# A change to a kernel

A Trainium2 kernel in raw Bass. Each change is traced through the code before it is run; then its result is given, and at the end why.

## The inputs

From the reference program:

~~~python
kernel_name = 'mk_flamingo_gated_d1_seqx_r4_2958f5'
~~~

The reference program's inputs, by name, type and shape:

~~~text
x: float32 [16, 256, 256]
ctx_1024: float32 [16, 256, 256]
g_xattn: float32 [1]
g_ffn: float32 [1]
L0_xattn_igate_w: float32 [8, 768]
L0_xattn_igate_b: float32 [8]
L0_xattn_fgate_w: float32 [8, 768]
L0_xattn_fgate_b: float32 [8]
L0_xattn_ln_scale: float32 [256]
L0_ffn_gate_w: float32 [256, 8]
L0_ffn_ew1: float32 [8, 256, 512]
L0_ffn_ew2: float32 [8, 256, 512]
L0_ffn_ew3: float32 [8, 512, 256]
L0_ffn_sw1: float32 [256, 512]
L0_ffn_sw2: float32 [256, 512]
L0_ffn_sw3: float32 [512, 256]
~~~

## The kernel

This version passes the check below. Parts that the changes do not touch are left out, as marked.

~~~python
import math
from contextlib import ExitStack
import concourse.bass as bass
from concourse import mybir
F32 = mybir.dt.float32
F16 = mybir.dt.float16
BF16 = mybir.dt.bfloat16
I32 = mybir.dt.int32
U32 = mybir.dt.uint32
ALU = mybir.AluOpType
ACT = mybir.ActivationFunctionType
AX = mybir.AxisListType
P = 128
# ... lines 14 to 20 left out
def wait_from(eng, sem, value):
    if isinstance(value, int) and value <= 0:
        return
    eng.wait_ge(sem, value)
class Steps:
    def __init__(self, eng, sem, base=0):
        self.eng, self.sem, self.base, self.n = eng, sem, base, 0
# ... lines 28 to 37 left out
def looped(eng, unroll, first, end, step):
    with eng.Fori(0, (end - first) // unroll) as i:
        for u in range(unroll):
            step(unroll * i + (first + u), (first + u) % unroll, i + (first + u) // unroll)
def within(b, lag, batches):
    return not isinstance(b, int) or 0 <= b - lag < batches
def flamingo_block(nc, x, ctx_in, g_xattn, g_ffn, igate_w, igate_b, fgate_w, fgate_b, ln_scale,
                   gate_w, ew1, ew2, ew3, sw1, sw2, sw3, out):
    B, S, D = x.shape
    NH = igate_w.shape[0]
    DH = D // NH
    VW = DH + 1
    E = gate_w.shape[1]
    HID = ew1.shape[2]
    TPB = S // P
    TT = B * TPB
# ... lines 54 to 57 left out
    assert BH == P and DH == 32 and HID == 4 * P and TPB == 2
    QK_SCALE = DH ** -0.5
    HSIDE = TPB * (NH // 2) * (DH + 1)
    KH = HID // P
    PIECE = C * HID
    PIECES = 3 * (E + 1)
    TOP = 2
    NT = (TOP * TT * P + E * (P - 1)) // P
# ... lines 66 to 71 stand in the diff
            return stack.enter_context(nc.sbuf_tensor(name, shape, dt))
        def sem(name):
            return es.enter_context(nc.semaphore(name))
# ... lines 75 to 77 left out
        qk = nc.dram_tensor("qk_split", [B, 2, 2, NH, DH, S], F16, kind="Internal").ap()
        slots = nc.dram_tensor("slots", [FILL * (B - 2) * P, ROW // 2], U32, kind="Internal").ap()
        slots_h = slots.bitcast(F16)
        slots_k = slots.rearrange("(k p) w -> p k w", p=P)
        am = nc.dram_tensor("gate_parts", [3, 2, BH, S], BF16, kind="Internal").ap()
        ident = sb("ident", [P, P], F32)
        ident_h = sb("ident_h", [P, P], F16)
# ... lines 85 to 90 left out
        xr = xr_w[:].bitcast(F16)
        rg = sb("rg", [P, C, E], F32)
        rg16 = sb("rg16", [P, 2, C, E], F16)
        half = sb("half", [P, TT], F32)
# ... lines 95 to 103 left out
        early = ExitStack()
        with early:
            shared_pieces = sb("shared_pieces", [P, 3, 2, PIECE], F16, early)
# ... lines 107 to 112 left out
            ks = sb("ks", [P, 2, NH, S], F16, early)
            qs = sb("qs", [P, 2, NH, S], F16, early)
            a_rows = sb("a_rows", [P, 2, NH, S], BF16, early)
            m_rows = sb("m_rows", [P, 2, NH, S], BF16, early)
            loading = ExitStack()
            with loading:
# ... lines 119 to 122 left out
                gw = sb("gw", [P, 2, 2, C, 2 * NH], F16, loading)
                gw_tmp = sb("gw_tmp", [P, C, 2 * NH], F32, loading)
                split = sb("split", [P, 4, 2, 2, C, S], F16, loading)
                g_tok = sb("g_tok", [P, TPB, 2, BH], F32, loading)
                am32 = sb("am32", [P, 2, S], F32, loading)
                am_r = sb("am_r", [P, 2, S], F32, loading)
                am_p = sb("am_p", [P, 3, 2, S], BF16, loading)
            ones, zf, zt, lf, cs, nd, en_h = (xr_w[:, k, 0:S].bitcast(F32) for k in range(7))
# ... lines 131 to 142 left out
            xn = sb("xn", [P, 2, TPB, D], F32, early)
        w16 = sb("w16", [P, PIECES, 2, PIECE], F16)
        xt = sb("xt", [P, 4, 2 * C, P], F16)
        slot_xt = sb("slot_xt", [P, 4, 2 * C, P], F16)
        slot_i = sb("slot_i", [P, TOP, TT], U32)
        tile_e = sb("tile_e", [P, NT], I32)
# ... lines 149 to 186 stand in the diff
        hid_x = [turning[:, 2 + k].rearrange("p (c s) -> p c s", s=P) for k in range(2)]
        meta = xr_w[:, :, D:ROW // 2].bitcast(F32)
        gates_ps = ps[:, 4, :].rearrange("p (t g n) -> p t g n", t=TPB, g=2)
# ... lines 190 to 192 left out
        consts, pool_step, half_set = sem("consts"), sem("pool_step"), sem("half_set")
# ... lines 194 to 202 left out
        dve_step, x_stats_done, division, residual_added = (
            sem(n) for n in ("dve_step", "x_stats_done", "division", "residual_added"))
        heads_in = [sem(f"heads_in{u}") for u in range(2)]
        arg_ready, s_ready, decay_ready, c_ready, h_ready, h_read = (
            sem(n) for n in ("arg_ready", "s_ready", "decay_ready", "c_ready", "h_ready", "h_read"))
# ... lines 208 to 214 left out
        row_normal, row_hi, row_lo = sem("row_normal"), sem("row_hi"), sem("row_lo")
# ... lines 216 to 226 left out
        piece_hi, piece_lo = sem("piece_hi"), sem("piece_lo")
        up1, up2, silu, hid_ready, hid_hi, hid_lo, down_done = (
            sem(n) for n in ("up1", "up2", "silu", "hid_ready", "hid_hi", "hid_lo", "down_done"))
        y_ready, y_out = sem("y_ready"), sem("y_out")
# ... lines 231 to 233 left out
        def _(sp):
# ... lines 235 to 264 left out
            def load_piece(src, slot):
                sp.dma_start(stage[:, slot], src).then_inc(stage_in[slot], 16)
            def expert_piece(e, m):
                w, chunks = ((ew1, C), (ew2, C), (ew3, KH))[m]
                return w[at(e)].rearrange("e (c p) n -> p (e c) n", c=chunks)
            sw_pieces = [w.rearrange("(c p) n -> p c n", p=P) for w in (sw1, sw2, sw3)]
            for k in range(2):
                load_piece(sw_pieces[k], k)
# ... lines 273 to 277 left out
            def turn_rows(b, u):
                sp.wait_ge(row_lo, b + 1)
                if not isinstance(b, int) or b > 1:
                    sp.wait_ge(logits_done, TPB * (b - 1))
                sp.sem_inc(turn_order, 1)
                for t in range(TPB):
                    sp.dma_start_transpose(slot_xt[:, 2 * u + t],
                                           xr[:, at(TPB * b + t), 0:2 * D].rearrange("p o d -> p (o d)")
                                           ).then_inc(row_turned[2 * u + t], 16)
            def turn_pair(m, q, last_use=None):
                if not isinstance(m, int) or m > 1:
                    sp.wait_ge(up2, 2 * m - 2)
                    sp.sem_inc(turn_order, 1)
                for t in range(TPB):
                    sp.dma_start_transpose(xt[:, 2 * q + t],
                                           xr[:, at(TPB * m + t), 0:2 * D].rearrange("p o d -> p (o d)")
                                           ).then_inc(xt_in[2 * q + t], 16)
# ... lines 295 to 300 stand in the diff
                    load_piece(sw_pieces[2], 0)
                if 2 < b < 5:
                    sp.wait_ge(piece_lo, b - 1)
                    load_piece(expert_piece(0, b - 3), b % 2)
# ... lines 305 to 311 stand in the diff
            for b in range(B - 2, B):
# ... lines 313 to 332 stand in the diff
                wait_from(sp, up2, TT + k - 3)
                sp.sem_inc(turn_order, 1)
                sp.dma_start_transpose(slot_xt[:, u], slots_h[at(P * k, P), 0:2 * D]).then_inc(slot_xt_in[u], 16)
            def turn_hid(k, u):
                sp.wait_ge(hid_lo, TT + k + 1)
                sp.sem_inc(turn_order, 1)
                if not isinstance(k, int) or k > 1:
                    sp.wait_ge(down_done, TT + k - 1)
                sp.sem_inc(turn_order, 1)
# ... lines 342 to 353 stand in the diff
            for k in range(NT - 4, NT):
                turn_hid(k, k)
            for p in range(2):
                sp.wait_ge(added[p], 16 * ((NT + 1 - p) // 2))
        @block.gpsimd
        def _(pool):
            order = Steps(pool, pool_step)
            order.then(nc.gpsimd.memset(ident[:], 0.0))
            order.then(nc.gpsimd.affine_select(out=ident[:], in_=ident[:], compare_op=ALU.not_equal, fill=1.0,
# ... lines 363 to 365 left out
            order.then(nc.gpsimd.affine_select(out=causal[:], in_=causal[:], compare_op=ALU.is_ge, fill=MASKED,
# ... lines 367 to 370 left out
            order.then(nc.gpsimd.affine_select(out=earlier[:], in_=earlier[:], compare_op=ALU.is_ge, fill=0.0,
# ... lines 372 to 374 left out
            nc.gpsimd.iota(pad_row[:, D + E:D + E + 1].bitcast(I32), pattern=[[0, 1]], base=TT * P,
                           channel_multiplier=1).then_inc(pad_set, 1)
            order.then(nc.gpsimd.memset(meta, 0.0))
            nc.gpsimd.iota(xr_w[:, :, D + E:D + E + 1].bitcast(I32), pattern=[[P, TT], [0, 1]], base=0,
                           channel_multiplier=1).then_inc(meta_set, 1)
            nc.gpsimd.memset(eps[:], LN_EPS)
            nc.gpsimd.memset(half[:], -0.5).then_inc(half_set, 1)
# ... lines 382 to 390 left out
            def reciprocal_root(n, tiles):
                pool.wait_ge(var_ready, n)
                nc.gpsimd.tensor_tensor(rstd[:, tiles], small[:, 6, tiles], half[:, tiles], ALU.pow).then_inc(rstd_ready, 1)
# ... lines 394 to 397 left out
            def scale(b, slot):
# ... lines 399 to 402 left out
                nc.gpsimd.tensor_tensor(h_scale[:, slot], h_scale[:, slot], half[:, 0:TPB], ALU.pow).then_inc(h_std, 1)
                pool.wait_ge(h_std, b + 1)
                nc.gpsimd.tensor_tensor(h_shift[:, slot], h_shift[:, slot], h_scale[:, slot], ALU.mult).then_inc(h_rstd, 1)
            def residual(b, slot):
# ... lines 407 to 411 left out
                nc.gpsimd.tensor_tensor(x_n, x_n, h_n, ALU.add).then_inc(residual_added, 1)
            def x1_factors(b, slot):
# ... lines 414 to 418 left out
                nc.gpsimd.tensor_tensor(x1_scale[:, slot], x1_scale[:, slot], half[:, 0:TPB], ALU.pow).then_inc(x1_std, 1)
                pool.wait_ge(x1_std, b + 1)
                nc.gpsimd.tensor_tensor(x1_shift[:, slot], x1_shift[:, slot], x1_scale[:, slot], ALU.mult).then_inc(x1_rstd, 1)
            def row_low(b, slot):
                pool.wait_ge(row_hi, b + 1)
                rows = xr[:, at(TPB * b, TPB)]
                nc.gpsimd.tensor_tensor(rows[:, :, D:2 * D], xn[:, slot], rows[:, :, 0:D], ALU.subtract).then_inc(row_lo, 1)
# ... lines 426 to 436 left out
            looped(pool, 2, 4, B, finish)
            for b in range(B, B + 4):
                finish(b, b % 2, 0)
# ... lines 440 to 445 stand in the diff
            order.then(nc.gpsimd.iota(pairs_i[:], pattern=[[16, (NT + 1) // 2], [0, 2]], base=-16, channel_multiplier=0))
            order.then(nc.gpsimd.tensor_copy(pairs_f[:], pairs_i[:]))
            nc.gpsimd.memset(ones_t[:], 1.0).then_inc(numbers, 1)
# ... lines 449 to 452 left out
            for k in range(TOP):
# ... lines 454 to 459 left out
            def add_rows(k, u, i):
                pool.wait_ge(ye_ready, k + 1)
                if not isinstance(k, int) or k > 2:
                    earlier_adds = pool.value_load(adds_before[0:1, at(k)], min_val=16, max_val=16 * NT)
# ... lines 464 to 473 left out
            looped(pool, 4, 4, NT - 3, add_rows)
            for k in range(NT - 3, NT):
                add_rows(k, k % 4, k // 4)
        @block.scalar
        def _(act):
# ... lines 479 to 491 left out
            def high(b, u, i):
# ... lines 493 to 496 left out
                nc.scalar.activation(split[:, u % 4, 0, 0], ps[:, p], ACT.Copy).then_inc(hi_ready, 1)
                act.wait_ge(k_tr, b + 1)
                nc.scalar.activation(split[:, u % 4, 1, 0], ps[:, 2 + p], ACT.Copy).then_inc(hi_ready, 1)
                act.wait_ge(c_in[u], 16 * i + 16)
                nc.scalar.activation(v_ext[:, at(TPB * b, TPB), :, 0:DH],
                                     c_raw[:, u].rearrange("p t (h d) -> p t h d", h=NH), ACT.Copy).then_inc(v_ready, 1)
                if not isinstance(b, int) or b > 0:
# ... lines 504 to 522 left out
            def normal_rows(b, slot):
                act.wait_ge(x1_rstd, b + 1)
                wait_from(act, row_lo, b - 1)
                for t in range(TPB):
                    last = nc.scalar.activation(xn[:, slot, t], xs[:, at(TPB * b + t)].rearrange("p o d -> p (o d)"),
                                                ACT.Identity, bias=x1_shift[:, slot, t:t + 1],
                                                scale=x1_scale[:, slot, t:t + 1])
                last.then_inc(row_normal, 1)
                act.wait_ge(row_normal, b + 1)
                nc.scalar.activation(xr[:, at(TPB * b, TPB), 0:D], xn[:, slot], ACT.Copy).then_inc(row_hi, 1)
            def piece_high(k, slot, turn):
                act.wait_ge(stage_in[slot], 16 * turn + 16)
                piece = shared_pieces[:, k, 0] if isinstance(k, int) and k < 3 else w16[:, at(k), 0].rearrange(
                    "p o n -> p (o n)")
                nc.scalar.activation(piece, stage[:, slot], ACT.Copy, scale=W_SCALE).then_inc(piece_hi, 1)
            def decays_and_normal(b, u, i):
                for pair in range(NH // 2):
                    decays(NH // 2 * b + pair, pair % 2)
                    if pair == 1 and within(b, 4, B):
                        normal_rows(b - 4, u)
                    if pair == 2 and within(b, 2, B):
                        normal_heads(b - 2, u)
                if isinstance(b, int) and 1 <= b < 4:
                    piece_high(b - 1, (b - 1) % 2, (b - 1) // 2)
            for b in range(6):
                decays_and_normal(b, b % 2, 0)
            looped(act, 2, 6, B, decays_and_normal)
            def gate_silu(n, p):
# ... lines 551 to 560 stand in the diff
                e = act.value_load(tile_e[0:1, at(k)], min_val=0, max_val=E - 1)
                act.wait_ge(down_done, TT + k + 1)
                act.wait_ge(slot_meta_in[u], 16 * i + 16)
                if isinstance(k, int) and k == 0:
                    act.wait_ge(y_out, 16 * B)
                if not isinstance(k, int) or k > 1:
                    act.wait_ge(added[u % 2], 32 * i + 16 * (u // 2))
                nc.scalar.activation(y[:, u % 2], ps[:, 4 + u % 2, 0:D], ACT.Copy,
                                     scale=slot_meta[:, u, 0:E].bitcast(F32)[:, at(e)]).then_inc(ye_ready, 1)
                if ahead:
# ... lines 571 to 596 stand in the diff
                if not isinstance(k, int) or k > 1:
                    act.wait_ge(hid_turned[u % 2], 32 * i + 16 * (u // 2))
                nc.scalar.activation(hid_s[u % 2][:, 0:HID], hid[:], ACT.Copy).then_inc(hid_hi, 1)
            def expert_step(k, u, i):
                gate_silu(TT + k, u % 2)
                split_high(k, u, i)
                if not isinstance(k, int) or k > 1:
                    expert_y(k - 2, (u - 2) % 4, i if u > 1 else i - 1, True)
            act.wait_ge(piece_lo, PIECES)
            act.wait_ge(scattered, 16 * TOP * TT)
# ... lines 607 to 610 left out
            looped(act, 4, 4, NT - 3, expert_step)
            for k in range(NT - 3, NT):
                expert_step(k, k % 4, k // 4)
            for k in range(NT - 2, NT):
                expert_y(k, k % 4, k // 4, False)
        @block.vector
        def _(dve):
            order = Steps(dve, dve_step)
            def layer_stats(tiles):
# ... lines 620 to 622 left out
                nc.vector.tensor_tensor(s[:, 1], me, mo, ALU.subtract)
# ... lines 624 to 628 left out
            def gate_weights():
# ... lines 630 to 636 left out
                nc.vector.tensor_tensor(gw[:, :, 1], gw_sum[:], gw[:, :, 0], ALU.subtract).then_inc(gw_ready, 1)
# ... lines 638 to 642 left out
            for first, end in ((0, B // 2), (B // 2, B)):
                looped(dve, 4, first, end, x_stats)
# ... lines 645 to 648 left out
            def queries(b, u, i):
                p = u % 2
                wait_from(dve, q_tr, b - 1)
                for t in range(TPB):
                    n = TPB * b + t
                    last = nc.vector.tensor_scalar(qn[:, p, t], xs[:, at(n)].rearrange("p o d -> p (o d)"),
                                                   mean[:, at(n)], rstd[:, at(n)], ALU.subtract, ALU.mult)
                last.then_inc(qn_ready, 1)
            def low(b, u, i):
                p = u % 2
                for w in range(2):
                    dve.wait_ge(hi_ready, 2 * b + w + 1)
                    nc.vector.tensor_tensor(split[:, u, w, 1].rearrange("p c s -> p (c s)"), ps[:, 2 * w + p],
                                            split[:, u, w, 0].rearrange("p c s -> p (c s)"),
                                            ALU.subtract).then_inc(lo_ready, 1)
# ... lines 664 to 670 left out
            looped(dve, 4, 4, B - 4, queries_and_low)
# ... lines 672 to 684 left out
            ig, fg = ps[:, 5, 0:S], ps[:, 5, S:2 * S]
# ... lines 686 to 689 left out
            order.then(nc.vector.tensor_tensor(lf[:], zf[:], zt[:], ALU.subtract))
# ... lines 691 to 697 left out
            order.then(nc.vector.tensor_tensor(am32[:], am_r[:], am_p[:, 1], ALU.subtract))
# ... lines 699 to 701 left out
            nc.vector.tensor_scalar(en[:].rearrange("p t n -> p (t n)"), ps[:, 6, 0:S], DEN_EPS, None,
# ... lines 703 to 708 left out
            def mix(n, pair, j):
                q = pair % 2
                if j == 0:
                    dve.wait_ge(decay_ready, n + 1)
                    wait_from(dve, h_ready, n - 3)
# ... lines 714 to 716 left out
            def divide(b, slot, side, part):
# ... lines 718 to 720 left out
                if part == 0:
                    dve.wait_ge(h_ready, 2 * (m + 1))
# ... lines 723 to 732 left out
                else:
# ... lines 734 to 736 left out
                    if not isinstance(b, int) or b > 1:
                        dve.wait_ge(residual_added, b - 1)
# ... lines 739 to 750 left out
            def residual_stats(b, slot, t):
                if t == 0:
                    dve.wait_ge(residual_added, b + 1)
                    wait_from(dve, x1_mv_ready, b - 1)
                done = nc.vector.bn_stats(x1_bn[:, slot, t], xs[:, at(TPB * b + t)].rearrange("p o d -> p (o d)"))
                if t == TPB - 1:
                    done.then_inc(x1_stats, 1)
# ... lines 758 to 761 left out
            def piece_low(k, slot):
                dve.wait_ge(piece_hi, k + 1)
                w = shared_pieces[:, k] if isinstance(k, int) and k < 3 else w16[:, at(k)].rearrange("p o g n -> p (o g) n")
                nc.vector.scalar_tensor_tensor(w[:, 1], stage[:, slot], W_SCALE, w[:, 0], ALU.mult,
                                               ALU.subtract).then_inc(piece_lo, 1)
            def mix_and_finish(b, u, i):
                for k in range(NH):
                    if k == 1 and within(b, 2, B):
                        dve.wait_ge(h_read, 2 * (b - 1))
                    if k == 2 and within(b, 2, B):
                        dve.wait_ge(h_stats, b - 1)
                    if k == 7 and within(b, 3, B):
                        dve.wait_ge(x1_stats, b - 2)
                        wait_from(dve, x1_rstd, b - 4)
                    if within(b, 0, B):
                        mix(NH // 2 * b + k // 2, k // 2, k % 2)
                    if within(b, 1, B):
                        divide(b - 1, 1 - u, k // 4, k % 4)
                    if within(b, 2, B):
                        if k == 1:
                            head_stats(b - 2, u)
                        if k == 2:
                            head_mean_var(b - 2, u)
                    if within(b, 3, B):
                        if k == 3:
                            residual_stats(b - 3, 1 - u, 0)
                        if k == 5:
                            residual_stats(b - 3, 1 - u, 1)
                        if k == 7:
# ... lines 791 to 800 stand in the diff
            by_expert = lambda a: a.unsqueeze(1).broadcast_to([P, TT, E])
            def pick(k, values, best):
                order.then(nc.vector.tensor_reduce(top[:, best], values[:], AX.X, ALU.max))
                order.then(nc.vector.tensor_tensor(tmp[:], values[:], by_tile(top[:, best]), ALU.is_equal))
                order.then(nc.vector.tensor_tensor(tmp[:], tmp[:], by_expert(rev[:]), ALU.mult))
                order.then(nc.vector.tensor_reduce(top[:, 2], tmp[:], AX.X, ALU.max))
                order.then(nc.vector.tensor_tensor(hot[:, k], tmp[:], by_tile(top[:, 2]), ALU.is_equal))
            def read_logits():
                dve.wait_ge(logits_done, TT)
                dve.wait_ge(numbers, 1)
                lg_t = lg[:].rearrange("p (b t) e -> p b t e", t=TPB)
# ... lines 812 to 816 left out
            def first_choice():
                read_logits()
                pick(0, lg, 0)
                order.then(nc.vector.scalar_tensor_tensor(lg[:], hot[:, 0], -3e38, lg[:], ALU.mult, ALU.add))
            def second_choice():
                pick(1, lg, 1)
                nc.vector.tensor_tensor(hot_b[:], hot[:, 0], hot[:, 1], ALU.add).then_inc(hot_ready, 1)
                nc.vector.tensor_tensor(top[:, 3], top[:, 1], top[:, 0], ALU.subtract).then_inc(gap_ready, 1)
            def softmax_weights():
                dve.wait_ge(gap_exp, 1)
                order.then(nc.vector.tensor_scalar(top[:, 5], top[:, 4], 1.0, None, ALU.add))
                order.then(nc.vector.reciprocal(top[:, 6], top[:, 5]))
                order.then(nc.vector.tensor_scalar(top[:, 6], top[:, 6], gains[:, 1:2], None, ALU.mult))
                order.then(nc.vector.tensor_tensor(top[:, 7], top[:, 4], top[:, 6], ALU.mult))
            def expert_weights():
                order.then(nc.vector.tensor_tensor(tmp[:], hot[:, 0], by_tile(top[:, 6]), ALU.mult))
                order.then(nc.vector.tensor_tensor(pos[:], hot[:, 1], by_tile(top[:, 7]), ALU.mult))
                dve.wait_ge(meta_set, 1)
                nc.vector.tensor_tensor(meta[:, :, 0:E], tmp[:], pos[:], ALU.add).then_inc(meta_set, 1)
            def routing_ranks():
# ... lines 837 to 839 left out
                for e in range(E):
                    last = nc.vector.tensor_tensor_scan(cum[:, :, e], ones_t[:], totals[:, :, e], 0.0, ALU.mult, ALU.add)
                order.then(last)
                order.then(nc.vector.tensor_tensor(pos[:], cum[:], totals, ALU.subtract))
                order.then(nc.vector.tensor_tensor(pos[:], pos[:], before, ALU.add))
            def expert_starts():
                order.then(nc.vector.tensor_tensor(fill[:], cum[:, TT - 1, :].unsqueeze(2).broadcast_to([P, E, TT]),
                                                   thresh[:].unsqueeze(1).broadcast_to([P, E, TT]), ALU.is_gt))
                order.then(nc.vector.tensor_reduce(per_e[:, 0], fill[:], AX.X, ALU.add))
                order.then(nc.vector.tensor_tensor_scan(per_e[:, 1], ones_t[:, 0:E], per_e[:, 0], 0.0, ALU.mult, ALU.add))
                order.then(nc.vector.tensor_tensor(per_e[:, 2], per_e[:, 1], per_e[:, 0], ALU.subtract))
                order.then(nc.vector.tensor_scalar(per_e[:, 3], per_e[:, 2], float(P), None, ALU.mult))
                order.then(nc.vector.tensor_tensor(pos[:], pos[:], by_expert(per_e[:, 3]), ALU.add))
            def pick_slot(k):
                order.then(nc.vector.tensor_tensor(tmp[:], pos[:], hot[:, k], ALU.mult))
                order.then(nc.vector.tensor_reduce(slot_f[:, k], tmp[:], AX.X, ALU.add))
            def both_slots():
                pick_slot(0)
                pick_slot(1)
                nc.vector.tensor_copy(slot_i[:], slot_f[:]).then_inc(routed, 1)
            def routing_tiles():
                order.then(nc.vector.tensor_tensor(past[:], count_f[:].unsqueeze(2).broadcast_to([P, NT, E]),
                                                   per_e[:, 1].unsqueeze(1).broadcast_to([P, NT, E]), ALU.is_ge))
                order.then(nc.vector.tensor_reduce(tile_f[:], past[:], AX.X, ALU.add))
                order.then(nc.vector.tensor_scalar(tile_f[:], tile_f[:], float(E - 1), None, ALU.min))
                nc.vector.tensor_copy(tile_e[:], tile_f[:]).then_inc(routed, 1)
                order.then(nc.vector.tensor_tensor(past[:], past[:], per_e[:, 0].unsqueeze(1).broadcast_to([P, NT, E]),
                                                   ALU.mult))
                order.then(nc.vector.tensor_reduce(first_f[:, 0], past[:], AX.X, ALU.add))
                nc.vector.tensor_tensor(first_f[:, 1], first_f[:, 0], count_f[:], ALU.is_equal)
                order.then(nc.vector.tensor_scalar(first_f[:, 2], count_f[:], per_e[:, 1, E - 1:E], None, ALU.is_ge))
                order.then(nc.vector.tensor_tensor(first_f[:, 0], first_f[:, 1], first_f[:, 2], ALU.max))
                nc.vector.scalar_tensor_tensor(adds_before[:], first_f[:, 0], 16.0, pairs_f[:, 1:NT + 1], ALU.mult,
                                               ALU.add).then_inc(routed, 1)
            def hid_product(n, p):
                dve.wait_ge(silu, n + 1)
# ... lines 876 to 919 stand in the diff
                nc.vector.tensor_tensor(hid_s[u % 2][:, HID:2 * HID], hid[:], hid_s[u % 2][:, 0:HID],
                                        ALU.subtract).then_inc(hid_lo, 1)
# ... lines 922 to 929 stand in the diff
            for k in range(NT - 3, NT):
                expert_step(k, k % 4, k // 4)
        @block.tensor
        def _(pe):
# ... lines 934 to 949 left out
            def turn(b, u, i):
                p = u % 2
                wait_from(pe, lo_ready, 2 * b - 2)
                for done, src, bank in ((q_tr, qn[:, p], p), (k_tr, c_raw[:, u], 2 + p)):
# ... lines 954 to 957 left out
                    for t in range(TPB):
                        for c in range(C):
                            last = nc.tensor.transpose(ps[:, bank, S * c + P * t:S * c + P * (t + 1)],
                                                       src[:, t, P * c:P * (c + 1)], ident[:])
                    last.then_inc(done, 1)
                if not isinstance(b, int) or b > 0:
# ... lines 964 to 967 left out
            for g in range(2):
                for t in range(TPB):
                    last = nc.tensor.transpose(ps[:, 5, S * g + P * t:S * g + P * (t + 1)], g_tok[:, t, g, :], ident[:])
# ... lines 971 to 981 left out
            def exponents(b, u, turn, pair):
# ... lines 983 to 986 left out
                for j in range(2):
                    h = 2 * pair + j
                    bank = ps[:, 2 * q + j]
                    nc.tensor.matmul(bank[:, 0:S], a_rows[:, u, h, 0:P], m_rows[:, u, h, :], start=True, stop=False,
                                     skip_group_check=True)
                    nc.tensor.matmul(bank[:, S:S + P], a_rows[:, u, h, P:S], m_rows[:, u, h, P:S], start=False,
# ... lines 993 to 997 left out
            def scores(b, u, pair):
                n = NH // 2 * b + pair
                for j in range(2):
                    h = 2 * pair + j
                    wait_from(pe, c_ready, 2 * n - 1 + j)
                    nc.tensor.matmul(ps[:, 4 + j, 0:S], ks[:, u, h, 0:P], qs[:, u, h, :], start=True, stop=True)
                    nc.tensor.matmul(ps[:, 4 + j, S:S + P], ks[:, u, h, P:S], qs[:, u, h, P:S], start=True,
                                     stop=True).then_inc(s_ready, 1)
            def heads(b, pair, logits_of=None):
# ... lines 1007 to 1021 left out
                last.then_inc(h_ready, 1)
            def logits(b, slot, turn, t):
                pe.wait_ge(row_turned[2 * slot + t], 16 * turn + 16)
                if isinstance(b, int) and b == 0:
                    pe.wait_ge(rg_ready, 1)
                terms = [(c, a, g) for c in range(C) for a, g in SPLIT]
                for k, (c, a, g) in enumerate(terms):
                    last = nc.tensor.matmul(ps[:, 6 + t, at(LOGITS + E * b, E)], slot_xt[:, 2 * slot + t, C * a + c],
# ... lines 1030 to 1036 stand in the diff
                        exponents(*ahead)
                    if pair >= 2 or not first:
                        heads(b if pair >= 2 else b - 1, (pair - 2) % (NH // 2), done)
                    if ahead:
# ... lines 1041 to 1047 left out
                for u in range(2):
                    attend(2 * i + u, u, i)
            attend(B - 2, 0, B // 2 - 1)
            attend(B - 1, 1, B // 2 - 1, last=True)
# ... lines 1052 to 1058 stand in the diff
            def ranks():
                pe.wait_ge(hot_ready, 1)
                nc.tensor.matmul(ps[:, 4, 0:TT * E], earlier[:], hot_b[:].rearrange("p t e -> p (t e)"), start=True,
                                 stop=True)
                nc.tensor.matmul(ps[:, 4, TT * E:2 * TT * E], ones_b[:], hot_b[:].rearrange("p t e -> p (t e)"), start=True,
                                 stop=True).then_inc(ranks_done, 1)
            def up_pair(n, p, q, w):
                wait_from(pe, hid_ready, n - 1)
                for m, done in ((0, up1), (1, up2)):
                    for jj in range(2):
                        j = 2 * p + jj
                        terms = [(c, a, g) for c in range(C) for a, g in ((0, 0), (1, 0), (0, 1))]
                        for k, (c, a, g) in enumerate(terms):
                            last = nc.tensor.matmul(ps[:, 2 * m + p, S * jj:S * (jj + 1)],
                                                    w[m][:, g, HID * c + P * j:HID * c + P * (j + 1)],
                                                    xt[:, 2 * q:2 * q + 2, C * a + c],
                                                    start=k == 0, stop=k == len(terms) - 1)
                    last.then_inc(done, 1)
            def down_pair(n, p, w):
                pe.wait_ge(hid_lo, n + 1)
                terms = [(jj, a, g) for jj in range(2) for a, g in SPLIT]
                for t in range(TPB):
# ... lines 1081 to 1087 stand in the diff
            def up(n, p, piece, x_t):
                wait_from(pe, hid_ready, n - 1)
                for m, done in ((0, up1), (1, up2)):
                    terms = [(c, a, g) for c in range(C) for a, g in SPLIT]
                    for k, (c, a, g) in enumerate(terms):
                        w = w16[:, at(piece + m), g, HID * c:HID * (c + 1)].rearrange("p o n -> p (o n)")
                        last = nc.tensor.matmul(ps[:, 2 * m + p], x_t[:, D * a + P * c:D * a + P * (c + 1)], w,
                                                start=k == 0, stop=k == len(terms) - 1)
                    last.then_inc(done, 1)
            def down(n, piece, h_t, bank=5):
                terms = [(c, a, g) for c in range(KH) for a, g in SPLIT]
                for k, (c, a, g) in enumerate(terms):
                    w = w16[:, at(piece + 2), g, D * c:D * (c + 1)].rearrange("p o n -> p (o n)")
                    last = nc.tensor.matmul(ps[:, bank, 0:D], h_t[:, HID * a + P * c:HID * a + P * (c + 1)], w,
                                            start=k == 0, stop=k == len(terms) - 1)
                last.then_inc(down_done, 1)
# ... lines 1104 to 1110 left out
            sw = [shared_pieces[:, k] for k in range(3)]
            def shared_step(n, u, i):
                m, p, q = 2 * i + u // 2, u % 2, u // 2
                if p == 0:
# ... lines 1115 to 1135 stand in the diff
                pe.reg_load(expert_of[u], tile_e[0:1, at(k)])
            def pieces_of(u):
                return 3 + 3 * pe.snap(expert_of[u], min_val=0, max_val=E - 1)
            def expert_step(k, u, i):
# ... lines 1140 to 1147 stand in the diff
                    down_expert(k - 2, (u - 2) % 4, i if u > 1 else i - 1, pieces_of((u - 2) % 4))
            pe.wait_ge(routed, 2)
            load_expert(0, 0)
            pe.wait_ge(piece_lo, PIECES)
            for k in range(4):
                expert_step(k, k, 0)
            looped(pe, 4, 4, NT - 3, expert_step)
            for k in range(NT - 3, NT):
                expert_step(k, k % 4, k // 4)
            for k in range(NT - 2, NT):
# ... lines 1158 to 1161 left out
def kernel(**inputs):
# ... lines 1163 to 1168 left out
    for name in _INS:
        a = _np.ascontiguousarray(inputs[name])
        arrays[f"in_{name}_dram"] = a
        args.append(nc.dram_tensor(f"in_{name}_dram", a.shape, _mybir.dt.from_np(a.dtype), kind="ExternalInput").ap())
    b, s, d = inputs['x'].shape
# ... lines 1174 to 1177 left out
~~~

## The check

Each version is built for the chip and then run in the instruction-level simulator with its race detector on. The run must end, and the outputs must be finite and agree with the reference within bounds. A version can fail by a data race, a semaphore race, a deadlock, NaN or inf, wrong values, a read of memory that it has not written, or a refusal by the build. The simulator fills memory that was never written with NaN and refuses most reads of bytes that still belong to an earlier tile. The race detector takes semaphore waits and drains, with what follows from them, as order. Queue order serves between TensorE's matmuls and transposes, except in the row-tile case below; on another engine it does not order a compute instruction's write after an earlier compute instruction's read, whatever the distance. It also counts as data races, when nothing orders them, two engines on one PSUM bank and 32-partition quadrant, reads included; two matmuls from different row tiles of one tiling mode into one bank and quadrant; and two Pool instructions in which different Q7 cores both read or both write the same 16 partitions, the cores being counted from each operand's start partition. A wait on an engine's compute instruction covers its earlier compute instructions. Most reads of SBUF or PSUM bytes last written under another tensor's name are refused, padding included.

## Change 1, to the kernel above

~~~diff
--- before.py
+++ after.py
@@ -66,6 +66,8 @@
     FILL = -(-NT // (B - 2))
     ROW = 2 * D + 32
     LOGITS = 272
+    LAG = 5
+    FIRST = 6
     es = ExitStack()
     with es:
         def sb(name, shape, dt, stack=es):
@@ -149,38 +151,36 @@
         adds_before = sb("adds_before", [P, NT], I32)
         act_g = sb("act_g", [P, HID], F32)
         hid = sb("hid", [P, HID], F32)
-        hid_t = sb("hid_t", [P, 2, HID], F16)
+        hid_t = sb("hid_t", [P, 2, 2, HID], F16)
         y = sb("y", [P, 2, D], F32)
-        routing = ExitStack()
-        with routing:
-            lg = sb("lg", [P, TT, E], F32, routing)
-            hot = sb("hot", [P, TOP, TT, E], BF16, routing)
-            hot_b = sb("hot_b", [P, TT, E], BF16, routing)
-            pos = sb("pos", [P, TT, E], F32, routing)
-            spare = w16[:, PIECES - 3:PIECES].rearrange("p k g n -> p (k g n)").bitcast(F32)
-            room = [0]
-            def scratch(shape):
-                size = math.prod(shape)
-                flat = spare[:, room[0]:room[0] + size]
-                room[0] += size
-                return flat if len(shape) == 1 else flat.rearrange(
-                    "p (a b) -> p a b" , b=shape[1])
-            cum = scratch([TT, E])
-            top = scratch([8, TT])
-            slot_f = scratch([TOP, TT])
-            per_e = scratch([4, E])
-            past = scratch([NT * E // 2]).bitcast(BF16).rearrange("p (n e) -> p n e", e=E)
-            tile_f = scratch([NT])
-            count_i = scratch([NT]).bitcast(I32)
-            count_f = scratch([NT])
-            pairs_i = scratch([NT + 1]).bitcast(I32)
-            pairs_f = scratch([NT + 1])
-            first_f = scratch([3, NT])
-            rev = scratch([E])
-            thresh = scratch([TT])
-            ones_t = scratch([TT])
-            tmp = scratch([TT * E]).rearrange("p (t e) -> p t e", e=E)
-            fill = lg[:].rearrange("p t e -> p (t e)").rearrange("p (e t) -> p e t", e=E)
+        spare = w16[:, PIECES - 3:PIECES].rearrange("p k g n -> p (k g n)").bitcast(F32)
+        room = [0]
+        def scratch(shape):
+            size = math.prod(shape)
+            flat = spare[:, room[0]:room[0] + size]
+            room[0] += size
+            return flat if len(shape) == 1 else flat.rearrange(
+                "p (a b) -> p a b" , b=shape[1])
+        cum = scratch([TT, E])
+        lg = scratch([TT, E])
+        pos = scratch([TT, E])
+        hot = scratch([TOP * TT * E // 2]).bitcast(BF16).rearrange("p (k t e) -> p k t e", k=TOP, e=E)
+        hot_b = scratch([TT * E // 2]).bitcast(BF16).rearrange("p (t e) -> p t e", e=E)
+        top = scratch([8, TT])
+        slot_f = scratch([TOP, TT])
+        per_e = scratch([4, E])
+        past = scratch([NT * E // 2]).bitcast(BF16).rearrange("p (n e) -> p n e", e=E)
+        tile_f = scratch([NT])
+        count_i = scratch([NT]).bitcast(I32)
+        count_f = scratch([NT])
+        pairs_i = scratch([NT + 1]).bitcast(I32)
+        pairs_f = scratch([NT + 1])
+        first_f = scratch([3, NT])
+        rev = scratch([E])
+        thresh = scratch([TT])
+        ones_t = scratch([TT])
+        tmp = scratch([TT * E]).rearrange("p (t e) -> p t e", e=E)
+        fill = lg[:].rearrange("p t e -> p (t e)").rearrange("p (e t) -> p e t", e=E)
         slot_meta = sb("slot_meta", [P, 4, ROW // 2 - D], U32)
         turning = stage[:].rearrange("p k n -> p (k n)").bitcast(F16).rearrange("p (k n) -> p k n", k=4)
         hid_s = [turning[:, k] for k in range(2)]
@@ -295,6 +295,8 @@
             sp.wait_ge(pad_set, 1)
             for b in range(2, 6):
                 load_heads(b, b % 2, b // 2)
+                if b == 5:
+                    turn_rows(0, 0)
                 fill_slots(b)
                 if b == 2:
                     sp.wait_ge(piece_lo, 1)
@@ -305,7 +307,7 @@
             def load_and_turn(b, u, i):
                 load_heads(b, u, i)
                 fill_slots(b)
-                turn_rows(b - 6, u)
+                turn_rows(b - LAG, (u - LAG) % 2)
             for b in range(6, 8):
                 load_and_turn(b, b % 2, b // 2)
             looped(sp, 2, 8, B - 2, load_and_turn)
@@ -313,20 +315,24 @@
                 load_and_turn(b, b % 2, b // 2)
             for m in range(2):
                 turn_pair(m, m)
-            for b in range(B - 6, B):
+            for b in range(B - LAG, B - 2):
                 turn_rows(b, b % 2)
+            turn_pair(2, 0)
+            turn_rows(B - 2, 0)
+            turn_pair(3, 1)
+            turn_rows(B - 1, 1)
             def store_shared(m):
                 sp.wait_ge(y_ready, m + 1)
                 sp.dma_start(out_v[:, at(TPB * m, TPB)], y[:]).then_inc(y_out, 16)
-            def next_piece(n):
-                if n < PIECES - 4:
-                    sp.wait_ge(piece_lo, n + 3)
-                    load_piece(expert_piece((n + 1) // 3, (n + 1) % 3), n % 2)
-            for n in range(1, TT - 1):
+            def next_piece(k):
+                sp.wait_ge(piece_lo, k - 1)
+                load_piece(expert_piece((k - 3) // 3, (k - 3) % 3), k % 2)
+            for n in range(4, TT):
                 if n % 2 == 0:
-                    store_shared(n // 2 - 1)
-                next_piece(n)
-                if n % 2 == 1 and n // 2 + 2 < B:
+                    store_shared(n // 2 - 2)
+                if 6 <= n <= PIECES:
+                    next_piece(n - 1)
+                if n % 2 == 1 and 3 < n // 2 + 2 < B:
                     turn_pair(n // 2 + 2, n // 2 % 2)
             sp.wait_ge(scattered, 16 * TOP * TT)
             def load_rows(k, u, i):
@@ -342,12 +348,14 @@
                 sp.dma_start_transpose(hid_x[u % 2], hid_s[u % 2]).then_inc(hid_turned[u % 2], 16)
             for k in range(4):
                 load_rows(k, k, 0)
-            store_shared(B - 1)
+            store_shared(B - 2)
             def turn_and_load(k, u, i):
                 turn_hid(k, u)
                 load_rows(k + 4, u, i + 1)
             for k in range(4):
                 turn_and_load(k, k, 0)
+                if k == 0:
+                    store_shared(B - 1)
             looped(sp, 4, 4, NT - 7, turn_and_load)
             for k in range(NT - 7, NT - 4):
                 turn_and_load(k, k % 4, k // 4)
@@ -440,6 +448,7 @@
             def number(dst, columns, pattern, base):
                 order.then(nc.gpsimd.iota(count_i[:, 0:columns], pattern=pattern, base=base, channel_multiplier=0))
                 order.then(nc.gpsimd.tensor_copy(dst, count_i[:, 0:columns]))
+            pool.wait_ge(row_lo, B)
             number(rev[:], E, [[-1, E]], E)
             number(thresh[:], TT, [[P, TT]], 0)
             number(count_f[:], NT, [[1, NT]], 0)
@@ -551,10 +560,10 @@
                 act.wait_ge(up1, n + 1)
                 wait_from(act, hid_ready, n)
                 nc.scalar.activation(act_g[:], ps[:, p], ACT.Silu, scale=1.0 / W_SCALE).then_inc(silu, 1)
-            def hid_high(n):
+            def hid_high(n, p):
                 act.wait_ge(hid_ready, n + 1)
-                wait_from(act, down_done, n)
-                nc.scalar.activation(hid_t[:, 0], hid[:], ACT.Copy).then_inc(hid_hi, 1)
+                wait_from(act, down_done, n - 1)
+                nc.scalar.activation(hid_t[:, p, 0], hid[:], ACT.Copy).then_inc(hid_hi, 1)
             def load_meta(k, u):
                 act.dma_start(slot_meta[:, u], slots[at(P * k, P), D:ROW // 2]).then_inc(slot_meta_in[u], 16)
             def expert_y(k, u, i, ahead=True):
@@ -571,26 +580,25 @@
                     load_meta(k + 2, (u + 2) % 4)
             def shared_step(n, p, i):
                 gate_silu(n, p)
-                hid_high(n)
-                if not isinstance(n, int) or 1 <= n < PIECES - 2:
-                    piece_high(n + 2, p, i + 1)
+                hid_high(n, p)
+                if not isinstance(n, int) or FIRST <= n < PIECES + 3:
+                    piece_high(n - 3, 1 - p, i - 2 + p)
             normal_rows(B - 4, 0)
             normal_heads(B - 2, 0)
+            normal_rows(B - 3, 1)
             act.wait_ge(h_ready, NH // 2 * B)
             shared_step(0, 0, 0)
             normal_heads(B - 1, 1)
-            normal_rows(B - 3, 1)
+            normal_rows(B - 2, 0)
+            shared_step(1, 1, 0)
+            normal_rows(B - 1, 1)
             act.wait_ge(residual_added, B)
-            shared_step(1, 1, 0)
-            normal_rows(B - 2, 0)
-            shared_step(2, 0, 1)
-            normal_rows(B - 1, 1)
-            for n in range(3, 7):
+            for n in range(2, 7):
                 shared_step(n, n % 2, n // 2)
             act.wait_ge(gap_ready, 1)
             nc.scalar.activation(top[:, 4], top[:, 3], ACT.Exp, scale=1.0 / W_SCALE).then_inc(gap_exp, 1)
-            looped(act, 2, 7, PIECES - 2, shared_step)
-            for n in range(PIECES - 2, TT):
+            looped(act, 2, 7, PIECES + 2, shared_step)
+            for n in range(PIECES + 2, TT):
                 shared_step(n, n % 2, n // 2)
             def split_high(k, u, i):
                 act.wait_ge(hid_ready, TT + k + 1)
@@ -791,10 +799,11 @@
                             residual_mean_var(b - 3, 1 - u)
                 if isinstance(b, int) and 1 <= b < 4:
                     piece_low(b - 1, (b - 1) % 2)
+            mix_and_finish(0, 0, 0)
             dve.wait_ge(rg_in, 16 * C)
             order.then(nc.vector.tensor_scalar(rg16[:, 0], rg[:], W_SCALE, None, ALU.mult))
             nc.vector.scalar_tensor_tensor(rg16[:, 1], rg[:], W_SCALE, rg16[:, 0], ALU.mult, ALU.subtract).then_inc(rg_ready, 1)
-            for b in range(4):
+            for b in range(1, 4):
                 mix_and_finish(b, b % 2, b // 2)
             looped(dve, 2, 4, B, mix_and_finish)
             by_tile = lambda a: a.unsqueeze(2).broadcast_to([P, TT, E])
@@ -876,44 +885,41 @@
                 dve.wait_ge(up2, n + 1)
                 wait_from(dve, hid_lo, n)
                 nc.vector.tensor_tensor(hid[:], act_g[:], ps[:, 2 + p], ALU.mult).then_inc(hid_ready, 1)
-            def hid_low(n):
+            def hid_low(n, p):
                 dve.wait_ge(hid_hi, n + 1)
-                nc.vector.tensor_tensor(hid_t[:, 1], hid[:], hid_t[:, 0], ALU.subtract).then_inc(hid_lo, 1)
+                nc.vector.tensor_tensor(hid_t[:, p, 1], hid[:], hid_t[:, p, 0], ALU.subtract).then_inc(hid_lo, 1)
             def shared_y(m):
                 dve.wait_ge(down_done, TPB * m + TPB)
                 wait_from(dve, y_out, 16 * m)
                 nc.vector.scalar_tensor_tensor(y[:], ps[:, 5].rearrange("p (t d) -> p t d", t=TPB), gains[:, 1:2],
                                                xs[:, at(TPB * m, TPB)], ALU.mult, ALU.add).then_inc(y_ready, 1)
             def shared_step(n, p, half, between=None):
+                if p == 0 and (not isinstance(n, int) or n >= 4):
+                    shared_y(half - 2)
                 hid_product(n, p)
-                if p == 0 and (not isinstance(n, int) or n > 0):
-                    shared_y(half - 1)
-                hid_low(n)
-                if not isinstance(n, int) or 1 <= n < PIECES - 2:
-                    if isinstance(n, int) and n == 1:
-                        dve.wait_ge(residual_added, B)
-                        dve.wait_ge(h_ready, NH // 2 * B)
-                    piece_low(n + 2, p)
+                hid_low(n, p)
+                if not isinstance(n, int) or FIRST <= n < PIECES + 3:
+                    piece_low(n - 3, 1 - p)
                 if between:
                     between()
             mix_and_finish(B, 0, 0)
+            mix_and_finish(B + 1, 1, 0)
             shared_step(0, 0, 0)
-            mix_and_finish(B + 1, 1, 0)
             shared_step(1, 1, 0)
             mix_and_finish(B + 2, 0, 0)
             shared_step(2, 0, 1)
             shared_step(3, 1, 1)
-            shared_step(4, 0, 2, first_choice)
-            shared_step(5, 1, 2, second_choice)
-            shared_step(6, 0, 3, routing_ranks)
-            shared_step(7, 1, 3, expert_starts)
-            shared_step(8, 0, 4, both_slots)
-            shared_step(9, 1, 4, softmax_weights)
-            shared_step(10, 0, 5, expert_weights)
-            shared_step(11, 1, 5, routing_tiles)
-            shared_step(12, 0, 6)
-            looped(dve, 2, 13, PIECES - 2, shared_step)
-            for n in range(PIECES - 2, TT):
+            shared_step(4, 0, 2)
+            shared_step(5, 1, 2, first_choice)
+            shared_step(6, 0, 3, second_choice)
+            shared_step(7, 1, 3, routing_ranks)
+            shared_step(8, 0, 4, expert_starts)
+            shared_step(9, 1, 4, both_slots)
+            shared_step(10, 0, 5, softmax_weights)
+            shared_step(11, 1, 5, expert_weights)
+            shared_step(12, 0, 6, routing_tiles)
+            looped(dve, 2, 13, PIECES + 2, shared_step)
+            for n in range(PIECES + 2, TT):
                 shared_step(n, n % 2, n // 2)
             def split_low(k, u):
                 dve.wait_ge(hid_hi, TT + k + 1)
@@ -922,8 +928,8 @@
             def expert_step(k, u, i):
                 hid_product(TT + k, u % 2)
                 split_low(k, u)
-                if isinstance(k, int) and k == 0:
-                    shared_y(B - 1)
+                if isinstance(k, int) and k < 2:
+                    shared_y(B - 2 + k)
             for k in range(4):
                 expert_step(k, k, 0)
             looped(dve, 4, 4, NT - 3, expert_step)
@@ -1030,7 +1036,7 @@
                                             rg16[:, g, c, :], start=k == 0, stop=k == len(terms) - 1)
                 last.then_inc(logits_done, 1)
             def attend(b, u, i, first=False, last=False):
-                done = (b - 6, u, i - 3) if not isinstance(b, int) or b > 5 else None
+                done = (b - LAG, 1 - u, i - 3 + u) if not isinstance(b, int) or b >= LAG else None
                 for pair in range(NH // 2):
                     ahead = (b, u, i, pair + 1) if pair < NH // 2 - 1 else None if last else (b + 1, 1 - u, i + u, 0)
                     if ahead:
@@ -1052,7 +1058,7 @@
             for pair in (2, 3):
                 heads(B - 1, pair)
             def late_logits(b):
-                if b == B - 6:
+                if b == B - LAG:
                     pe.wait_ge(h_read, 2 * B)
                 for t in range(TPB):
                     logits(b, b % 2, b // 2, t)
@@ -1081,7 +1087,7 @@
                     for k, (jj, a, g) in enumerate(terms):
                         j = 2 * p + jj
                         last = nc.tensor.matmul(ps[:, 5, D * t:D * (t + 1)],
-                                                hid_t[:, a, S * jj + P * t:S * jj + P * (t + 1)],
+                                                hid_t[:, p, a, S * jj + P * t:S * jj + P * (t + 1)],
                                                 w[2][:, g, D * j:D * (j + 1)], start=p == 0 and t == 0 and k == 0,
                                                 stop=p == 1 and k == len(terms) - 1, skip_group_check=True)
                 last.then_inc(down_done, 1)
@@ -1115,21 +1121,24 @@
                     for t in range(TPB):
                         pe.wait_ge(xt_in[2 * q + t], 16 * i + 16)
                 up_pair(n, p, q, sw)
-                if not isinstance(n, int) or n > 0:
-                    if p == 1:
-                        wait_from(pe, y_ready, m)
-                    down_pair(n - 1, 1 - p, sw)
+                if not isinstance(n, int) or n > 1:
+                    if p == 0:
+                        wait_from(pe, y_ready, m - 1)
+                    down_pair(n - 2, p, sw)
             pe.wait_ge(piece_lo, 3)
-            for n in range(4):
-                shared_step(n, n, 0)
-                if n < 3:
-                    late_logits(B - 6 + n)
-            for n in range(4, 8):
-                if n < 7:
-                    late_logits(B - 7 + n)
+            late_logits(B - 5)
+            shared_step(0, 0, 0)
+            late_logits(B - 4)
+            shared_step(1, 1, 0)
+            late_logits(B - 3)
+            shared_step(2, 2, 0)
+            late_logits(B - 2)
+            shared_step(3, 3, 0)
+            shared_step(4, 0, 1)
+            late_logits(B - 1)
+            for n in range(5, 8):
                 shared_step(n, n % 4, 1)
-                if n == 6:
-                    ranks()
+            ranks()
             looped(pe, 4, 8, TT, shared_step)
             expert_of = [pe.alloc_register(f"expert_of{u}") for u in range(4)]
             def load_expert(k, u):
@@ -1140,8 +1149,10 @@
                 up_expert(k, u, i, pieces_of(u))
                 if not isinstance(k, int) or k < NT - 1:
                     load_expert(k + 1, (u + 1) % 4)
-                if isinstance(k, int) and k == 0:
-                    down_pair(TT - 1, 1, sw)
+                if isinstance(k, int) and k < 2:
+                    if k == 0:
+                        pe.wait_ge(y_ready, B - 1)
+                    down_pair(TT - 2 + k, k, sw)
                 elif not isinstance(k, int) or k > 1:
                     if isinstance(k, int) and k == 3:
                         pe.wait_ge(y_ready, B)
~~~

### Trace

1. Hunks in order.
- LAG=5, FIRST=6 are new constants.
- `hid_t` gets a slot dimension; `lg`, `hot`, `hot_b`, `pos` move into `spare` (last three pieces of `w16`).
- SP: `turn_rows` lag 6 to 5, tail reordered; piece loads start at n=6; shared stores run one pair later.
- Pool: `wait_ge(row_lo, B)` before `number`.
- ACT: `hid_high` by slot, `piece_high(n-3)`, tail of `normal_rows`/`normal_heads` reordered.
- DVE: `rg16` made after `mix_and_finish(0)`; `shared_y(half-2)` first; pieces n-3; routing one step later; two waits removed.
- PE: `done` lag 5, late logits interleaved differently, `down_pair(n-2)`, drain over expert steps 0 and 1.

2. Sizes. BH=128, DH=32 and pairs 2, 3 closing a batch fit NH=8, B=16, D=256, C=2, S=256, TT=32. E=8 gives PIECES=27, NT=71, and the loop lengths divide: 7..29 by 2, 13..29 by 2, 8..32 by 4. E=8 agrees with these.

3. Does scratch fit? `spare` holds 3·2·1024 fp16 = 3072 fp32 words. The tensors are 256·3 (cum, lg, pos) + 256 (hot) + 128 + 256 (top) + 64 + 32 + 284 + 71·3 + 72·2 + 213 + 8 + 32 + 32 + 256 = 2686. It fits. The removed tensors were 3584 bytes, `hid_t` grows 2048, and `slot_meta` (256) no longer reuses their place; space falls.

4. May DVE and Pool write `spare` while it still carries early tensors? `row_lo` B follows `row_hi` B on ACT, which follows the last `x1_rstd`, hence DVE's last `residual_mean_var`, `residual_added` B and PE's heads. So Pool's `number` is ordered. DVE writes `lg` only after `logits_done` TT, `numbers` 1 and `silu` 6. All three chains cover the `xn` users.

5. When is `spare` overwritten by weights? Pieces 24..26 are `piece_high(n-3)` at n=27..29. Routing ends on DVE at n=12, `ranks` on PE after step 7, the Exp on ACT after n=6. ACT's `hid_ready` wait covers DVE, which waited on `ranks_done`'s consumer chain. Ordered by a wide margin.

6. Piece indices. n=6: p=0, piece 3, slot 1, turn 3-2+0=1; slot 1 had pieces 1, 3. n=7: piece 4, slot 0, turn 2; slot 0 had 0, 2, 4. n=29: piece 26, slot 0, turn 13. SP at n=6 runs `next_piece(5)`: waits `piece_lo` 4 (pieces 0..3), loads slot 1; last n=27 loads piece 26. Piece 5 is needed at n=8. No cycle.

7. DVE lost `residual_added` B and `h_ready` waits before pieces. Is w16[3] still safe at n=6? `mix_and_finish(B+2)` runs `residual_stats(15)` with `residual_added` 16, before step 2. Pool's read of `xn` for row 15 is before `row_lo` 16, `turn_rows(15)`, late logits 15, then PE step 5, hence before ACT step 6. Covered.

8. `hid_t` reuse. `hid_high(n,p)` waits `down_done` n-1, so down n-2, the last reader of slot p, is complete. PE performs down n-2 in step n after `hid_lo` n-1, which DVE step n-2 gives. `hid` itself is guarded by `hid_hi` before `hid_low`.

9. Bank 5. PE n=4: m=2, waits `y_ready` 1, then down 2 clears the bank. DVE n=4 begins with `shared_y(0)`, waiting `down_done` 2, reached in PE step 3. General: at n=2m, `y_ready` m-1 comes from `shared_y(m-2)` at DVE step n. The y store: `shared_y(1)` at n=6 needs `y_out` 16 from SP's n=4. SP reaches it after `turn_rows(15)`, which depends on rows 15, already past by then. Last: m=13 stored at n=30.

10. Drain. DVE expert 0: `split_low(0)`, `shared_y(14)` with `down_done` 30 (down 29 in PE step 31) and `y_out` 16·14. PE expert 0: up, then `y_ready` 15, down 30; expert 1: down 31. DVE expert 1: `shared_y(15)`, `y_out` 240 from SP's `store_shared(14)` after `load_rows` 0..3, the last waiting only `up2` 32. SP's store 15 follows `turn_and_load(0)`, needing `hid_lo` 33 and `up2` 33. ACT's `expert_y(0)` waits `y_out` 256. PE's down of expert 1 waits `y_ready` 16. No ring of waits.

11. Tail order. ACT: rows 12, heads 14, rows 13, step 0, heads 15, rows 14, step 1, rows 15. This continues the loop's own order (rows b-4, then heads b-2). Rows 13 need DVE mix 16; heads 15 and rows 14 need mix 17, now before step 0; rows 15 need mix 18, after DVE step 1, which needs only ACT step 1. `xn` slot: rows 14 wait `row_lo` 13, freeing row 12's slot.

12. SP against PE. PE: late 11, 0, late 12, 1, late 13, 2, late 14, 3, 4, late 15. SP: pairs 0, 1, rows 11, 12, 13, pair 2 (`up2` 2, PE step 1), row 14 (`logits_done` 26, late 12), pair 3 (`up2` 4, PE step 3), row 15 (`logits_done` 28). Step 4 uses pair 2, step 6 pair 3. Pair 4 turns at n=5 with `up2` 6. Each wait is met by an earlier PE item.

13. Lag 5 in the loop. `done`: b=5 gives (0, slot 0, turn 2-3+1=0); b=6 (1, 1, 0); b=15 (10, 0, 5). SP issues row 0 at b=5, before load 6; SP slot (u-5)%2 agrees. Could SP's wait for `row_lo` b-4 starve PE? Rows b-5 come from ACT's step b-1, whose heads were loaded earlier, and `load_heads(b)` precedes the wait. DVE mix b-1 needs h through b-2 only. Pool's `finish` body is left out; its end bound B+4 fits a lag of 4. The peeling of `attend` is left out too; `pe.Fori(3, B // 2 - 1)` starts at b=6, so b=5 is static.

14. Routing. DVE `first_choice` after step 5; `second_choice` after step 6, which needs ACT's `piece_high(3)` in ACT step 6, before ACT's `gap_ready` wait. PE `ranks` waits `hot_ready` after step 7, and DVE step 7 needs nothing later from PE. Bank 4 is free of the shared steps' banks 0..3 and 5. `rg_ready` still comes well before attend 5.

15. Weighing. No fault appears. The riskiest access is `lg`/`hot` inside `spare` over dead early bytes, closed by `dve.wait_ge(logits_done, TT)` and `dve.wait_ge(numbers, 1)`; next is the lag 5 turning, where hidden Pool lines leave some doubt. The forecast is a pass.

Verdict before the run: it passes the check (chance of passing: 77 in 100).

### Result

The version passed the check. It also gave the right result on a Trainium2 chip.

## Why change 1 passed

A near version failed with a data race:

~~~text
RaceCondition: Single-core race (core 0)
WRITE(w16) without proper synchronization with prior op READ(xn) which is Pool instruction #207, but this WRITE is only synchronized with Pool instructions through #206.
Prior Instruction I-1032 :  PL TensorTensor wait:S[row_hi]>=15 out=[dt.float16@xr_set+15488:[[17408, 128], [544, 2], [1, 256]]] in=[dt.float32@xn_set:[[1024, 128], [1, 512]], dt.float16@xr_set+15232:[[17408, 128], [544, 2], [1, 256]]] op=AluOpType.subtract  update:S[row_lo]++1
Current Instruction I-1035 :  PL Iota out=[dt.int32@w16_set+26435:[[27648, 128], [1, 8]]] pattern=[[-1, 8]] base=8 channel_multiplier=0  update:S[pool_step]++1
~~~

From that version to this one:

~~~diff
--- before.py
+++ after.py
@@ -349,6 +349,5 @@
             for k in range(4):
                 load_rows(k, k, 0)
-            for m in range(B - 2, B):
-                store_shared(m)
+            store_shared(B - 2)
             def turn_and_load(k, u, i):
                 turn_hid(k, u)
@@ -356,4 +355,6 @@
             for k in range(4):
                 turn_and_load(k, k, 0)
+                if k == 0:
+                    store_shared(B - 1)
             looped(sp, 4, 4, NT - 7, turn_and_load)
             for k in range(NT - 7, NT - 4):
@@ -448,4 +449,5 @@
                 order.then(nc.gpsimd.iota(count_i[:, 0:columns], pattern=pattern, base=base, channel_multiplier=0))
                 order.then(nc.gpsimd.tensor_copy(dst, count_i[:, 0:columns]))
+            pool.wait_ge(row_lo, B)
             number(rev[:], E, [[-1, E]], E)
             number(thresh[:], TT, [[P, TT]], 0)
@@ -927,6 +929,6 @@
                 hid_product(TT + k, u % 2)
                 split_low(k, u)
-                if isinstance(k, int) and k < 3 and k % 2 == 0:
-                    shared_y(B - 2 + k // 2)
+                if isinstance(k, int) and k < 2:
+                    shared_y(B - 2 + k)
             for k in range(4):
                 expert_step(k, k, 0)
~~~

The easiest break was Pool's first routing write. Routing scratch, `count_i` included, lies in `spare`, the last three pieces of `w16`. These bytes overlap the freed `xn`, which Pool's `row_low` reads.

`pool.wait_ge(row_lo, B)` before `number(rev[:], E, [[-1, E]], E)` keeps it right: `row_lo` reaches 16 only when every `row_low` has completed.

The near version lacked that wait. Its message names the pair. I-1032 waits `row_hi` >= 15, so it is `row_low` for b=14, reading `xn`. I-1035 is the first `iota` of `number`, writing 8 int32 at word 26435. `spare` starts at 24·1024 = 24576, and `count_i` at 1504 + 284 + 71 = 1859 within it; the sum is 26435.

`row_low(15)` in between gave too little order. `normal_rows(15)` waits `row_lo` 14, so `row_hi` 16 likely vouches for reads only through b=13.

The deciding rule is the stated check: queue order on an engine other than TensorE does not order a compute instruction's write after an earlier compute instruction's read. The message confirms it. The other differing hunks, the last two stores and `shared_y`, have no part in this race. The near version on a chip: not run.

The trace in hindsight. The forecast was right. 

Step 4 decided it: "`row_lo` B" before `number`. It traced the producers upstream of that semaphore but did not name Pool's own earlier `xn` read as the danger; only step 7 mentions that read, for another write. Step 15 then ranked `lg`/`hot` as riskiest, with `logits_done` and `numbers`, rather than Pool's `count_i`.

Step 2 took E=8; the message's row of 27648 words is 27·1024, so PIECES is 27, and its `iota` covers 8 columns. The scratch total of 2686 recounts.

Step 13 rested on left-out `finish` and `attend` lines, and step 14 partly on that peeling; the passing run settles both in the simulator.

To carry over. When scratch is moved onto bytes of a freed tensor, list that tensor's last readers and writers, including, off TensorE, those on the writer's own engine, and find a semaphore wait or an explicit drain covering each. On Pool, program order did not count as that wait for the checker.
